# GNN layer kernel: source-index load ordering in the first propagation sweep, and the exponent range in the cross-partition softmax carry

A Trainium2 kernel in raw Bass, reviewed for correctness before it was run.

## The reference

~~~python
import numpy as np
import jax
import jax.numpy as jnp
def _softmax(x, axis=-1):
    return jax.nn.softmax(x, axis=axis)
def _gelu(x):
    return jax.nn.gelu(x, approximate=True)
def _silu(x):
    return jax.nn.silu(x)
def _sigmoid(x):
    return jax.nn.sigmoid(x)
def _layernorm(x, axis=-1, eps=1e-05):
    m = jnp.mean(x, axis=axis, keepdims=True)
    v = jnp.var(x, axis=axis, keepdims=True)
    return (x - m) / jnp.sqrt(v + eps)
def _scatter_add(tgt, idx, src, axis=0):
    return tgt.at[idx].add(src)
def _segment_sum(src, seg, n):
    return jax.ops.segment_sum(src, seg, n)
kernel_name = 'mk_gnn_preln_d2_gnn_r32_1cb998'
def setup_inputs(seed: int=0):
    np.random.seed(seed)
    _w = jnp.asarray
    def _rec_inputs():
        import jax
        import jax.numpy as jnp
        _gk = jax.random.key(seed)
        x = -0.000202 + 1 * jax.random.normal(jax.random.fold_in(_gk, 1), (50000, 64), jnp.float32)
        src = jax.random.randint(jax.random.fold_in(_gk, 2), (50000,), 0, 50000, jnp.int32)
        dst = jax.random.randint(jax.random.fold_in(_gk, 3), (50000,), 0, 50000, jnp.int32)
        _o = jnp.argsort(dst, stable=True)
        src = src[_o]
        dst = dst[_o]
        edge_attr_16 = 0.000254156 + 0.999948 * jax.random.normal(jax.random.fold_in(_gk, 11), (50000, 16), jnp.float32)
        edge_weight = jax.random.uniform(jax.random.fold_in(_gk, 13), (50000,), jnp.float32, 0.0, 1)
        return (x, src, dst, edge_attr_16, edge_weight)
    x, src, dst, edge_attr_16, edge_weight = _rec_inputs()
    def _L0_gnn_setup():
        import jax, jax.numpy as jnp
        import numpy as np
        NUM_LAYERS = 3
        key = jax.random.key(seed)
        k1, k2, k3 = jax.random.split(key, 3)
        N, D, E = (3125, 64, 1250000)
        emb = jax.random.normal(k1, (N, D), dtype=jnp.float32)
        edge_attr = jax.random.uniform(k2, (E,), dtype=jnp.float32)
        edge_index = jax.random.randint(k3, (2, E), 0, N, dtype=jnp.int64)
        return {'emb': emb, 'edge_attr': edge_attr, 'edge_index': edge_index}
    _L0_gnn_all = _L0_gnn_setup()
    _L0_gnn_in = {k: v for k, v in _L0_gnn_all.items() if k in ()}
    del _L0_gnn_all
    def _L1_gnn_setup():
        import jax, jax.numpy as jnp
        import numpy as np
        N, E, D, ED = (50000, 25000, 64, 16)
        H1 = 2 * D + ED
        def _forward(x, edge_weights, W_att1, b_att1, W_att2, b_att2, W_lin, b_lin, W_ih, b_ih, W_hh, b_hh, edge_idx):
            num_nodes = x.shape[0]
            src = edge_idx[0]
            dst = edge_idx[1]
            lin_x = x @ W_lin.T + b_lin
            feat = jnp.concatenate([x[src], edge_weights, x[dst]], axis=1)
            h = jax.nn.relu(feat @ W_att1.T + b_att1)
            scores = (h @ W_att2.T + b_att2)[:, 0]
            m = jax.ops.segment_max(scores, src, num_segments=num_nodes)
            e = jnp.exp(scores - m[src])
            denom = jax.ops.segment_sum(e, src, num_segments=num_nodes)
            alpha = e / denom[src]
            msg = jax.ops.segment_sum(alpha[:, None] * lin_x[dst], src, num_segments=num_nodes)
            gi = x @ W_ih.T + b_ih
            gh = msg @ W_hh.T + b_hh
            i_r, i_z, i_n = jnp.split(gi, 3, axis=1)
            h_r, h_z, h_n = jnp.split(gh, 3, axis=1)
            r = jax.nn.sigmoid(i_r + h_r)
            z = jax.nn.sigmoid(i_z + h_z)
            n = jnp.tanh(i_n + r * h_n)
            new_h = (1.0 - z) * n + z * msg
            deg = jax.ops.segment_sum(jnp.ones_like(scores), src, num_segments=num_nodes)
            return jnp.where(deg[:, None] > 0, new_h, x)
        key = jax.random.key(seed)
        ks = jax.random.split(key, 16)
        s = 0.05
        inp = {'x': jax.random.normal(ks[0], (N, D), jnp.float32), 'edge_idx': jax.random.randint(ks[1], (2, E), 0, N, jnp.int64), 'edge_weights': jax.random.normal(ks[2], (E, ED), jnp.float32), 'W_att1': jax.random.normal(ks[3], (H1, H1), jnp.float32) * s, 'b_att1': jnp.zeros((H1,), jnp.float32), 'W_att2': jax.random.normal(ks[4], (1, H1), jnp.float32) * s, 'b_att2': jnp.zeros((1,), jnp.float32), 'W_lin': jax.random.normal(ks[5], (D, D), jnp.float32) * s, 'b_lin': jnp.zeros((D,), jnp.float32), 'W_ih': jax.random.normal(ks[6], (3 * D, D), jnp.float32) * s, 'b_ih': jnp.zeros((3 * D,), jnp.float32), 'W_hh': jax.random.normal(ks[7], (3 * D, D), jnp.float32) * s, 'b_hh': jnp.zeros((3 * D,), jnp.float32)}
        return inp
    _L1_gnn_all = _L1_gnn_setup()
    _L1_gnn_in = {k: v for k, v in _L1_gnn_all.items() if k in ('W_att1', 'b_att1', 'W_att2', 'b_att2', 'W_lin', 'b_lin', 'W_ih', 'b_ih', 'W_hh', 'b_hh')}
    del _L1_gnn_all
    return {'x': x, 'src': src, 'dst': dst, 'edge_attr_16': edge_attr_16, 'edge_weight': edge_weight, 'L1_gnn_W_att1': _L1_gnn_in['W_att1'], 'L1_gnn_b_att1': _L1_gnn_in['b_att1'], 'L1_gnn_W_att2': _L1_gnn_in['W_att2'], 'L1_gnn_b_att2': _L1_gnn_in['b_att2'], 'L1_gnn_W_lin': _L1_gnn_in['W_lin'], 'L1_gnn_b_lin': _L1_gnn_in['b_lin'], 'L1_gnn_W_ih': _L1_gnn_in['W_ih'], 'L1_gnn_b_ih': _L1_gnn_in['b_ih'], 'L1_gnn_W_hh': _L1_gnn_in['W_hh'], 'L1_gnn_b_hh': _L1_gnn_in['b_hh']}
def reference(x, src, dst, edge_attr_16, edge_weight, L1_gnn_W_att1, L1_gnn_b_att1, L1_gnn_W_att2, L1_gnn_b_att2, L1_gnn_W_lin, L1_gnn_b_lin, L1_gnn_W_ih, L1_gnn_b_ih, L1_gnn_W_hh, L1_gnn_b_hh):
    import jax
    import jax.numpy as jnp
    def _L0_gnn_ref(emb, edge_attr, edge_index):
        import jax, jax.numpy as jnp
        import numpy as np
        NUM_LAYERS = 3
        N = emb.shape[0]
        src, dst = (edge_index[0], edge_index[1])
        deg = jax.ops.segment_sum(edge_attr, dst, num_segments=N)
        dinv = jnp.where(deg > 0, jax.lax.rsqrt(deg), 0.0)
        w = dinv[src] * edge_attr * dinv[dst]
        alpha = jnp.float32(1.0 / (NUM_LAYERS + 1))
        x = emb
        out = x * alpha
        for _ in range(NUM_LAYERS):
            msgs = x[src] * w[:, None]
            x = jax.ops.segment_sum(msgs, dst, num_segments=N)
            out = out + x * alpha
        return out
    def _L1_gnn_ref(x, edge_idx, edge_weights, W_att1, b_att1, W_att2, b_att2, W_lin, b_lin, W_ih, b_ih, W_hh, b_hh):
        import jax, jax.numpy as jnp
        import numpy as np
        N, E, D, ED = (50000, 25000, 64, 16)
        H1 = 2 * D + ED
        def _forward(x, edge_weights, W_att1, b_att1, W_att2, b_att2, W_lin, b_lin, W_ih, b_ih, W_hh, b_hh, edge_idx):
            num_nodes = x.shape[0]
            src = edge_idx[0]
            dst = edge_idx[1]
            lin_x = x @ W_lin.T + b_lin
            feat = jnp.concatenate([x[src], edge_weights, x[dst]], axis=1)
            h = jax.nn.relu(feat @ W_att1.T + b_att1)
            scores = (h @ W_att2.T + b_att2)[:, 0]
            m = jax.ops.segment_max(scores, src, num_segments=num_nodes)
            e = jnp.exp(scores - m[src])
            denom = jax.ops.segment_sum(e, src, num_segments=num_nodes)
            alpha = e / denom[src]
            msg = jax.ops.segment_sum(alpha[:, None] * lin_x[dst], src, num_segments=num_nodes)
            gi = x @ W_ih.T + b_ih
            gh = msg @ W_hh.T + b_hh
            i_r, i_z, i_n = jnp.split(gi, 3, axis=1)
            h_r, h_z, h_n = jnp.split(gh, 3, axis=1)
            r = jax.nn.sigmoid(i_r + h_r)
            z = jax.nn.sigmoid(i_z + h_z)
            n = jnp.tanh(i_n + r * h_n)
            new_h = (1.0 - z) * n + z * msg
            deg = jax.ops.segment_sum(jnp.ones_like(scores), src, num_segments=num_nodes)
            return jnp.where(deg[:, None] > 0, new_h, x)
        return _forward(x, edge_weights, W_att1, b_att1, W_att2, b_att2, W_lin, b_lin, W_ih, b_ih, W_hh, b_hh, edge_idx)
    edge_index = jnp.stack([src, dst])
    h = jnp.maximum(_layernorm(x, axis=-1), 0.0)
    x = x + _L0_gnn_ref(h, edge_weight, edge_index)
    h = jnp.maximum(_layernorm(x, axis=-1), 0.0)
    x = x + _L1_gnn_ref(h, edge_index, edge_attr_16, L1_gnn_W_att1, L1_gnn_b_att1, L1_gnn_W_att2, L1_gnn_b_att2, L1_gnn_W_lin, L1_gnn_b_lin, L1_gnn_W_ih, L1_gnn_b_ih, L1_gnn_W_hh, L1_gnn_b_hh)
    return x
_drawn_inputs = setup_inputs
def setup_inputs(seed=0):
    import zlib
    import numpy as np
    out = dict(_drawn_inputs(seed))
    spreads = {'L1_gnn_b_att1': (0.0, 0.8),
     'L1_gnn_b_lin': (0.0, 0.285),
     'L1_gnn_b_ih': (0.0, 0.297),
     'L1_gnn_b_hh': (0.0, 0.573)}
    factors = {'edge_attr_16': 8.0, 'L1_gnn_W_att1': 8.0, 'L1_gnn_W_att2': 8.0, 'L1_gnn_W_hh': 3.42}
    for name, (base, spread) in spreads.items():
        noise = np.random.default_rng([zlib.crc32(name.encode()), seed]).standard_normal(out[name].shape)
        drawn = base * np.exp(spread * noise) if base else spread * noise
        out[name] = jnp.asarray(drawn.astype(out[name].dtype))
    for name, factor in factors.items():
        out[name] = (out[name] * factor).astype(out[name].dtype)
    return out
~~~

## The kernel before

This version produced NaN or inf:

~~~text
NonfiniteError: dt.float32@cols_set+12:[[40, 128], [1, 4]]_acted has 4 nonfinite elements, 0.78125%
~~~

Parts that the change does not touch are left out, as marked.

~~~python
from contextlib import ExitStack
import concourse.bass as bass
from concourse import mybir
F32 = mybir.dt.float32
I32 = mybir.dt.int32
U32 = mybir.dt.uint32
ALU = mybir.AluOpType
ACT = mybir.ActivationFunctionType
AX = mybir.AxisListType
P = 128
N = 50000
E = 50000
D = 64
ED = 16
H1 = 2 * D + ED
J = 392
NP = P * J
B = 7
NB = J // B
IT = NB // 2
FULL = N // J
REST = N - FULL * J
ROW_FIX = NP
ROW_ZERO = NP + P
ROWS = NP + 2 * P
PAD_KEY = 60000
OOB = 1000000.0
BIG = 1.0e30
TINY = 2.0 ** -116
EXP_MIN = -200.0
EPS = 1e-5
SORT = P * 512
SORT0 = SORT - NP
def build(nc, x, src, dst, edge_attr, edge_weight, W_att1, b_att1, W_att2, b_att2, W_lin, b_lin,
          W_ih, b_ih, W_hh, b_hh, out):
    with ExitStack() as ctx:
        def sb(name, shape, dt=F32):
            return ctx.enter_context(nc.sbuf_tensor(name, shape, dt))
        def sem(name):
            return ctx.enter_context(nc.semaphore(name))
        def dram(name, shape, dt=F32):
            return nc.dram_tensor(name, shape, dt, kind="Internal").ap()
# ... lines 43 to 90 left out
        ones = sb("ones", [P, P])
        cols = sb("cols", [P, 40])
        pos = m_all[:, 0:J]
        fixrow = sb("fixrow", [P, 1])
# ... lines 95 to 104 left out
        G = [sb(f"G{h}", [P, B * 128]) for h in range(2)]
        V = [sb(f"V{h}", [P, B * (D + 1)]) for h in range(2)]
        zrow = V[1][:, :]
        R = [sb(f"R{h}", [P, B * (D + 1)]) for h in range(2)]
        O = [sb(f"O{h}", [P, B * (D + 2)]) for h in range(2)]
        O2 = [sb(f"O2{h}", [P, B * D]) for h in range(2)]
        F = sb("F", [P, D + 1])
# ... lines 112 to 139 left out
        ps = [ctx.enter_context(nc.psum_tensor(f"ps{k}", [P, 512], F32)) for k in range(8)]
# ... lines 141 to 143 left out
        consts = sem("consts")
        ld_dst, ld_src, ld_ew, ld_x = sem("ld_dst"), sem("ld_src"), sem("ld_ew"), sem("ld_x")
        ld_ea, ld_key, ld_w, ld_node, ld_sorted = sem("ld_ea"), sem("ld_key"), sem("ld_w"), sem("ld_node"), sem("ld_sorted")
        zeroed = sem("zeroed")
# ... lines 148 to 183 left out
        SW = [Sweep(f"l{k}") for k in range(3)]
# ... lines 185 to 195 left out
        last_out = sem("last_out")
        C_C, C_IN, C_DEND, C_G0S, C_CS, C_NBC, C_NBG, C_MCI, C_MCO, C_ME, C_X0, C_X1, C_T0, C_T1, C_T2, C_T3, C_E0 = range(17)
        def col(k):
            return cols[:, k:k + 1]
        def at(tile, b, w=1, n=B):
            return tile[:, bass.ds(b * (n * w), n * w)]
        gates = [big[:, h * B * 5 * D:(h + 1) * B * 5 * D].rearrange("p (i w) -> p i w", w=5 * D) for h in range(2)]
        banks = [psH[0], psH[1], psH[2], psE]
        ED_PARTS = [(0, 14), (28, 5), (38, 4), (46, 5)]
        block = ctx.enter_context(nc.Block())
        @block.sync
        def _(sp):
# ... lines 208 to 217 left out
            load(ew, 0, edge_weight, 1, ld_ew)
            load(src_i, 0, src, 1, ld_src)
            sp.dma_start(kx[0:96, :], src[0:96 * 512].rearrange("(p j) -> p j", j=512)).then_inc(ld_key, 16)
            sp.dma_start(kx[96:97, :], src[96 * 512:97 * 512].rearrange("(p j) -> p j", j=512)).then_inc(ld_key, 16)
# ... lines 222 to 328 left out
        def _(pool):
            def gather(dst_ap, table, idx, bound, s):
                pool.indirect_dma_start(out=dst_ap, out_offset=None, in_=table,
                                        in_offset=bass.IndirectOffsetOnAxis(ap=idx, axis=0),
                                        bounds_check=bound, oob_is_err=False).then_inc(s, 16)
            def scatter(table, src_ap, idx, bound, s):
                pool.indirect_dma_start(out=table, out_offset=bass.IndirectOffsetOnAxis(ap=idx, axis=0), in_=src_ap,
                                        in_offset=None, bounds_check=bound, oob_is_err=False).then_inc(s, 16)
            pool.memset(ident[:, :], 0.0).then_inc(consts, 1)
            pool.iota(lin_i[:, :], pattern=[[1, 512]], base=0, channel_multiplier=512).then_inc(consts, 1)
# ... lines 339 to 389 left out
                            if k == 0:
                                gather(G[h][:, w * i:w * i + w], t_h, st[h][:, i:i + 1], NP - 1, s.g[h])
                            else:
                                gather(G[h][:, w * i:w * i + w], t_u[k - 1], st[h][:, i:i + 1], ROWS - 1, s.g[h])
                edge_part(k + 1)
            for h in range(2):
                pool.wait_ge(SW[2].s[h], 16 * IT)
            pool.wait_ge(fix_stored[2], 16)
            with pool.Fori(0, IT) as t:
                for h in range(2):
                    pool.wait_ge(nu_staged, 2 * t + h + 1)
                    pool.sem_inc(order, 1)
                    for i in range(B):
                        gather(G[h][:, D * i:D * i + D], t_u[2], st[h][:, i:i + 1], ROWS - 1, nu_g[h])
            for h in range(2):
                pool.wait_ge(nu_s[h], 32 * IT)
            pool.wait_ge(zeroed, 16 * (NB + 3))
            def at_gather(b, h):
                pool.wait_ge(at_staged, 2 * b + 2)
                pool.sem_inc(order, 1)
                for i in range(B):
                    gather(G[h][:, P * i:P * i + D], t_h2, st[h][:, i:i + 1], NP - 1, at_g[h])
                    gather(G[h][:, P * i + D:P * i + P], t_h2, st[h][:, B + i:B + i + 1], NP - 1, at_g[h])
            def at_scatter(b, h):
                w = D + 1
                pool.wait_ge(at_ss, b + 1)
                pool.wait_ge(at_r, 7 * b + 8)
                pool.sem_inc(order, 1)
                for i in range(B):
                    scatter(t_msg, R[h][:, w * i:w * i + w], sst[h][:, i:i + 1], NP - 1, at_s[h])
            at_gather(0, 0)
            with pool.Fori(0, IT - 1) as t:
                at_gather(2 * t + 1, 1)
                at_scatter(2 * t, 0)
                at_gather(2 * t + 2, 0)
                at_scatter(2 * t + 1, 1)
            at_gather(NB - 1, 1)
            at_scatter(NB - 2, 0)
            at_scatter(NB - 1, 1)
            pool.wait_ge(fix_ready[3], 2)
            scatter(t_msg, fixr[:, :], fix_i[:, :], NP - 1, fix_stored[3])
        @block.scalar
        def _(act):
            S = nc.scalar
            def stage(b, h, lists, s):
                for k, lst in enumerate(lists):
                    S.copy(st[h][:, k * B:k * B + B], at(lst, b)).then_inc(s, 1)
            act.wait_ge(sq_ask, 1)
            S.activation(tile_d[:, 0:J], tile_b[:, 0:J], ACT.Sqrt).then_inc(sq_given, 1)
            act.wait_ge(place_ready, 1)
            with act.Fori(0, IT) as t:
                for h in range(2):
                    act.wait_ge(ps_s[h], 16 * B * t)
                    S.copy(st[h][:, 0:B], at(dsts_i, 2 * t + h)).then_inc(ps_staged, 1)
                    S.copy(sv[h][:, :], at(place_v, 2 * t + h, 2)).then_inc(ps_staged, 1)
            act.wait_ge(sq_ask, 2)
            S.activation(tile_d[:, 0:J], tile_b[:, 0:J], ACT.Sqrt).then_inc(sq_given, 1)
            act.wait_ge(w_step, 1)
            S.copy(rhs1[:, 0:P], psH[0][:, 0:P]).then_inc(w_copied, 1)
            S.copy(rhs1[:, P:H1], psH[0][:, P:H1]).then_inc(w_copied, 1)
            S.copy(w1e[:, :], psH[1][0:ED, 0:H1]).then_inc(w_copied, 1)
            S.copy(whhT[:, :], psH[2][0:D, 0:3 * D]).then_inc(w_copied, 1)
            S.copy(rhs_n[0:D, 0:3 * D], psE[0:D, 0:3 * D]).then_inc(w_copied, 1)
            act.wait_ge(w_step, 2)
            S.copy(rhs_n[D:P, 0:2 * D], psH[0][D:P, 0:2 * D]).then_inc(w_copied, 1)
            S.copy(rhs_n[D:P, 3 * D:4 * D], psH[0][D:P, 2 * D:3 * D]).then_inc(w_copied, 1)
            S.copy(rhs_n[D:P, 4 * D:5 * D], psH[1][D:P, 0:D]).then_inc(w_copied, 1)
            S.copy(hrow[0:1, :], psH[2][0:1, 0:3 * D]).then_inc(w_copied, 1)
            act.wait_ge(node_ready, 1)
            with act.Fori(0, IT) as t:
                for h in range(2):
                    act.wait_ge(tw_s[h], 32 * t)
                    for i in range(B):
                        c = (2 * t + h) * B + i
                        S.activation(O[h][:, i * (D + 2):i * (D + 2) + D], big[:, bass.ds(c * D, D)], ACT.Relu,
                                     bias=shift[:, bass.ds(c, 1)], scale=rstd[:, bass.ds(c, 1)]).then_inc(tw_h, 1)
            def edge_part(k):
                b0, n = ED_PARTS[k]
                for h in range(2):
                    S.copy(st[h][:, 0:B], perm_i[:, (b0 + h) * B:(b0 + h + 1) * B]).then_inc(ed_staged, 1)
                def take(b, h, more):
                    act.wait_ge(ed_g[h], 8 * B * (b + 2 - h))
                    S.copy(at(edge_s, b, ED + 1), G[h][:, 0:B * (ED + 1)]).then_inc(ed_c, 1)
                    if more:
                        act.wait_ge(ed_c, b + 1)
                        S.copy(st[h][:, 0:B], at(perm_i, b + 2)).then_inc(ed_staged, 1)
                with act.Fori(0, n - 1) as t:
                    for h in range(2):
                        take(b0 + 2 * t + h, h, True)
                for h in range(2):
                    take(b0 + 2 * n - 2 + h, h, False)
            for k in range(3):
                s = SW[k]
                lst = src_i if k == 0 else row_i
                w = D + 2 if k == 0 else D
                if k == 0:
                    for h in range(2):
                        act.wait_ge(ed_g[h], 16 * B * ED_PARTS[0][1])
                    act.wait_ge(ed_c, 2 * ED_PARTS[0][1])
                    act.wait_ge(tw_x, NB)
                S.copy(st[0][:, 0:B], lst[:, 0:B]).then_inc(s.staged, 1)
                S.copy(st[1][:, 0:B], lst[:, B:2 * B]).then_inc(s.staged, 1)
                act.sem_inc(s.x, 14)
                with act.Fori(0, IT) as t:
                    for h in range(2):
                        b = 2 * t + h
                        if k == 0:
                            act.wait_ge(sw_small, 4 * b + 1)
                            S.activation(q7[h][1][:, :], q7[h][0][:, :], ACT.Sqrt).then_inc(sw_sq, 1)
                            act.wait_ge(sw_w, b + 1)
                            for i in range(B):
                                c = b * B + i
                                S.activation(big[:, bass.ds(c * D, D)], G[h][:, w * i:w * i + D], ACT.Copy,
                                             scale=w_e[:, bass.ds(c, 1)]).then_inc(s.v, 1)
                        act.wait_ge(s.v, 7 * b + 7)
                        act.wait_ge(s.g[h], 16 * B * (t + 1))
                        S.copy(st[h][:, 0:B], at(lst, b + 2)).then_inc(s.staged, 1)
                        act.wait_ge(s.s[h], 16 * t)
                        for i in range(B):
                            c = b * B + i
                            act.wait_ge(s.r, 7 * b + i + 2)
                            S.activation(O[h][:, D * i:D * i + D], R[h][:, D * i:D * i + D], ACT.Copy,
                                         scale=dinv[:, bass.ds(c, 1)]).then_inc(s.x, 1)
                act.wait_ge(s.staged, NB + 2)
                edge_part(k + 1)
            act.wait_ge(nodes_listed, 1)
            S.copy(st[0][:, 0:B], node_i[:, 0:B]).then_inc(nu_staged, 1)
            S.copy(st[1][:, 0:B], node_i[:, B:2 * B]).then_inc(nu_staged, 1)
            with act.Fori(0, IT) as t:
                for h in range(2):
                    b = 2 * t + h
                    act.wait_ge(nu_d, 16 * b + 1)
                    act.wait_ge(nu_g[h], 16 * B * (t + 1))
                    S.copy(st[h][:, 0:B], at(node_i, b + 2)).then_inc(nu_staged, 1)
                    act.wait_ge(nu_d, 16 * b + 14)
                    S.activation(q7[h][5][:, :], q7[h][4][:, :], ACT.Sqrt).then_inc(nu_q, 1)
                    act.wait_ge(nu_d, 16 * b + 16)
                    act.wait_ge(nu_s[h], 32 * t)
                    for i in range(B):
                        S.activation(R[h][:, D * i:D * i + D], V[h][:, D * i:D * i + D], ACT.Relu,
                                     bias=q7[h][1][:, i:i + 1], scale=q7[h][0][:, i:i + 1]).then_inc(nu_h, 1)
            def stage_at(b, h):
                for k, lst in enumerate((srcs_i, dsts_i)):
                    S.copy(st[h][:, k * B:k * B + B], at(lst, b)).then_inc(at_staged, 1)
            act.wait_ge(at_d, 1)
            act.wait_ge(nu_staged, NB + 2)
            for h in range(2):
                act.wait_ge(nu_g[h], 16 * B * IT)
                stage_at(h, h)
            with act.Fori(0, IT) as t:
                for h in range(2):
                    b = 2 * t + h
                    ea = at(edge_s, b, ED + 1).rearrange("p (j w) -> p j w", w=ED + 1)[:, :, 0:ED]
                    S.copy(ea7[h][:, :].rearrange("p (j w) -> p j w", w=ED), ea).then_inc(at_ea, 1)
                    act.wait_ge(at_t, 3 * b + 1)
                    S.copy(ftS[h][:, 0:512], psT[0][:, :]).then_inc(at_c, 1)
                    act.wait_ge(at_t, 3 * b + 2)
                    S.copy(ftS[h][:, 512:B * P], psT[1][:, 0:B * P - 512]).then_inc(at_c, 1)
                    act.wait_ge(at_t, 3 * b + 3)
                    S.copy(eaT[h][:, :], psE[0:B * ED, 0:P]).then_inc(at_c, 1)
                    act.wait_ge(at_d, 7 * b + 7)
                    S.activation(e14[h][:, :], q14[h][:, :], ACT.Exp).then_inc(at_e, 1)
                    act.wait_ge(at_e, b + 1)
                    for i in range(B):
                        S.activation(V[h][:, i * (D + 1):i * (D + 1) + D], G[h][:, i * P + D:i * P + P], ACT.Copy,
                                     scale=e14[h][:, B + i:B + i + 1]).then_inc(at_v, 1)
                    act.wait_ge(at_s[h], 16 * B * t)
                    S.copy(sst[h][:, :], at(scat_i, b)).then_inc(at_ss, 1)
                    act.wait_ge(at_v, 7 * b + 7)
                    act.wait_ge(at_g[h], 32 * B * (t + 1))
                    stage_at(b + 2, h)
            act.wait_ge(sq_ask, 3)
            S.activation(cols[:, C_E0:C_E0 + 4], cols[:, C_T0:C_T0 + 4], ACT.Exp).then_inc(sq_given, 1)
            with act.Fori(0, IT) as t:
                for h in range(2):
                    b = 2 * t + h
                    act.wait_ge(gr_d, 10 * b + 3)
                    for i in range(B):
                        S.activation(G[h][:, i * P + D:i * P + P], V[h][:, i * (D + 1):i * (D + 1) + D], ACT.Copy,
                                     scale=q7[h][1][:, i:i + 1]).then_inc(gr_u, 1)
                    act.wait_ge(gr_t, 2 * b + 1)
                    S.copy(ftS[h][:, 0:512], psT[0][:, :]).then_inc(gr_c, 1)
                    act.wait_ge(gr_t, 2 * b + 2)
                    S.copy(ftS[h][:, 512:B * P], psT[1][:, 0:B * P - 512]).then_inc(gr_c, 1)
                    pre = gates[h]
                    act.wait_ge(gr_p, 7 * b + 14)
                    S.activation(pre[:, :, 0:2 * D], pre[:, :, 0:2 * D], ACT.Sigmoid).then_inc(gr_a, 1)
                    act.wait_ge(gr_d, 10 * b + 5)
                    S.activation(pre[:, :, 2 * D:3 * D], pre[:, :, 2 * D:3 * D], ACT.Tanh).then_inc(gr_a, 1)
        @block.tensor
        def _(pe):
            T = nc.tensor
            turn = [0]
            def asked():
                turn[0] += 1
                pe.wait_ge(ask, turn[0])
            pe.wait_ge(consts, 6)
            asked()
            T.transpose(psC[0:1, 0:P], tile_d[:, J - 1:J], ident[:, :])
            T.transpose(psC[0:1, P:2 * P], col(C_C), ident[:, :]).then_inc(given, 1)
            asked()
# ... lines 591 to 619 left out
            with pe.Fori(0, IT) as t:
                for h in range(2):
# ... lines 622 to 632 left out
                    for i in range(B):
                        o = psH[i // 3][:, (i % 3) * H1:(i % 3 + 1) * H1]
                        if i % 3 == 0:
                            pe.wait_ge(at_sc, 7 * b + min(i + 3, B))
                        T.matmul(o, ftS[h][:, i * P:(i + 1) * P], rhs1[:, :], start=True, stop=False)
                        T.matmul(o, eaT[h][:, :], rhs_e[:, i * H1:(i + 1) * H1], start=False, stop=False)
# ... lines 639 to 668 left out
        def _(dve):
# ... lines 670 to 697 left out
            def runs(key, end):
# ... lines 699 to 701 left out
                link(v.memset(tc[:, 0:1], 0.0))
                link(v.tensor_tensor_scan(td, tc, tc, 0.0, ALU.max, ALU.max))
                link(v.tensor_scalar(tc, td, -1.0, 1.0, ALU.mult, ALU.add))
                link(v.tensor_tensor(end, tc, tb, ALU.mult))
# ... lines 706 to 712 left out
            dve.wait_ge(place_set, 16)
            link(v.tensor_scalar(td, pos[:, :], fixrow[:, 0:1], None, ALU.subtract))
            link(v.tensor_tensor(td, td, end_d[:, :], ALU.mult))
            link(v.tensor_tensor(pl[:, :, 0], pos[:, :], td, ALU.subtract))
# ... lines 717 to 724 left out
            dve.sem_inc(place_ready, 1)
            link(v.tensor_scalar(tb, pl[:, :, 1], TINY, None, ALU.max))
            dve.sem_inc(sq_ask, 1)
            link(v.tensor_scalar(cbc[:, :], ones[:, 0:D + 1], col(C_C), None, ALU.mult))
            exchange()
            link(v.tensor_copy(cT[:, :], psC[0:D + 1, 0:P]))
# ... lines 731 to 744 left out
            link(v.scalar_tensor_tensor(out=sx[0][:, :].bitcast(I32), in0=kx[:, :], scalar=128.0,
                                        in1=sx[1][:, :].bitcast(I32), op0=ALU.add, op1=ALU.add))
            link(v.tensor_scalar(u1, u0, 16, None, ALU.logical_shift_left))
            link(v.tensor_tensor(u0, u1, lin, ALU.bitwise_or))
            link(v.tensor_scalar(mask[:, :], lin, 1, None, ALU.logical_shift_right))
            link(v.tensor_tensor(gray[:, :], lin, mask[:, :], ALU.bitwise_xor))
            def flip(k):
                s, d = (sx[cur[0]][:, :].bitcast(U32), sx[1 - cur[0]][:, :].bitcast(U32))
                link(v.tensor_scalar(mask[:, :], (gray if k else lin_i)[:, :], 31 - max(k, 1), 0x80000000,
                                     ALU.logical_shift_left, ALU.bitwise_and))
                link(v.tensor_tensor(d, s, mask[:, :], ALU.bitwise_xor))
                cur[0] ^= 1
            def compare(bit):
                a = sx[cur[0]][:, :].rearrange("p (a t s) -> p a t s", t=2, s=1 << bit)
                o = sx[1 - cur[0]][:, :].rearrange("p (a t s) -> p a t s", t=2, s=1 << bit)
                steps[0] += 2
                v.tensor_tensor(o[:, :, 0, :], a[:, :, 0, :], a[:, :, 1, :], ALU.min).then_inc(dv, 1)
                v.tensor_tensor(o[:, :, 1, :], a[:, :, 0, :], a[:, :, 1, :], ALU.max).then_inc(dv, 1)
                dve.wait_ge(dv, steps[0])
                cur[0] ^= 1
# ... lines 765 to 793 left out
            hi, lo = tile_a[:, :].bitcast(U32), tile_b[:, :].bitcast(U32)
            link(v.tensor_scalar(hi, packed, 16, None, ALU.logical_shift_right))
            link(v.tensor_scalar(lo, packed, 0xFFFF, None, ALU.bitwise_and))
            link(v.tensor_scalar(perm_i[:, 0:J], lo[:, 1:J + 1], float(E), None, ALU.min))
            link(v.tensor_scalar(tile_c[:, :], hi, 32768.0, -256.0, ALU.is_ge, ALU.mult))
            link(v.scalar_tensor_tensor(out=key_s[:, :], in0=hi, scalar=-128.0, in1=tile_c[:, :], op0=ALU.add, op1=ALU.add))
            link(v.tensor_scalar(srcs_i[:, 0:J], key_s[:, 1:J + 1], float(NP - 1), None, ALU.min))
            runs(key_s, end_s[:, :])
            link(v.tensor_scalar(start_s[:, :], ta, -BIG, None, ALU.mult))
            link(v.tensor_scalar(col(C_G0S), ta[:, 0:1], -1.0, 1.0, ALU.mult, ALU.add))
            link(v.tensor_tensor(col(C_CS), tc[:, J - 1:J], col(C_G0S), ALU.mult))
# ... lines 805 to 834 left out
            for i in range(B):
                pass
            link(v.tensor_tensor(nrow[0:1, 0:3 * D], brow[0:1, 0:3 * D], brow[0:1, 0:3 * D], ALU.max))
            link(v.tensor_tensor(hrow[0:1, :], hrow[0:1, :], brow[0:1, 3 * D:6 * D], ALU.add))
            link(v.tensor_tensor(nrow[0:1, 0:2 * D], nrow[0:1, 0:2 * D], hrow[0:1, 0:2 * D], ALU.add))
# ... lines 840 to 872 left out
            for k in range(3):
# ... lines 874 to 883 left out
                with dve.Fori(0, IT) as t:
                    for h in range(2):
                        b = 2 * t + h
                        dve.wait_ge(s.g[h], 16 * B * (t + 1))
                        if k == 0:
                            gv = G[h][:, 0:B * w].rearrange("p (i w) -> p i w", w=w)
                            v.tensor_scalar(q7[h][0][:, :], gv[:, :, D + 1], TINY, None, ALU.max).then_inc(sw_small, 1)
                            v.tensor_copy(at(row_i, b), gv[:, :, D]).then_inc(sw_small, 1)
                            v.scalar_tensor_tensor(out=q7[h][2][:, :], in0=gv[:, :, D + 1], scalar=0.0, in1=at(ew, b),
# ... lines 893 to 931 left out
                link(v.scalar_tensor_tensor(out=fixr[:, 0:D], in0=psC[:, P:P + D], scalar=keep_d[:, 0:1], in1=F[:, 0:D],
                                            op0=ALU.mult, op1=ALU.add))
                link(v.tensor_scalar(fixr[:, 0:D], fixr[:, 0:D], col(C_DEND), None, ALU.mult))
                dve.sem_inc(fix_ready[k], 1)
            dve.wait_ge(SW[2].x, 14 + J)
            nv = node_v[:, :].rearrange("p (j w) -> p j w", w=2)
            link(v.tensor_copy(node_i[:, 0:J], nv[:, :, 0]))
            dve.sem_inc(nodes_listed, 1)
            dve.sem_inc(nu_h, 14)
            with dve.Fori(0, IT) as t:
                for h in range(2):
                    b = 2 * t + h
                    dve.wait_ge(nu_g[h], 16 * B * (t + 1))
                    dve.wait_ge(nu_l[h], 16 * (t + 1))
                    dve.wait_ge(nu_s[h], 32 * t)
                    dve.wait_ge(nu_h, 14 * t + 7 * h + 7)
                    count = [0]
                    def step(ins):
                        count[0] += 1
                        ins.then_inc(nu_d, 1)
                        dve.wait_ge(nu_d, 16 * b + count[0])
                    step(v.scalar_tensor_tensor(out=V[h][:, 0:B * D], in0=G[h][:, 0:B * D], scalar=0.25,
                                                in1=O2[h][:, :], op0=ALU.mult, op1=ALU.add))
                    for i in range(B):
                        v.bn_stats(st6[h][:, i * 6:(i + 1) * 6], V[h][:, i * D:(i + 1) * D]).then_inc(nu_d, 1)
                    count[0] += B
                    dve.wait_ge(nu_d, 16 * b + count[0])
                    q = q7[h]
                    norm(st6[h][:, :].rearrange("p (i w) -> p i w", w=6), q[2][:, :], q[3][:, :], q[0][:, :], q[4][:, :], step)
                    dve.wait_ge(nu_q, b + 1)
                    step(v.reciprocal(q[0][:, :], q[5][:, :]))
                    step(v.scalar_tensor_tensor(out=q[1][:, :], in0=q[2][:, :], scalar=-0.5, in1=q[0][:, :],
                                                op0=ALU.mult, op1=ALU.mult))
            dve.wait_ge(ed_c, NB)
            dve.wait_ge(nu_h, 14 + J)
            for h in range(2):
                dve.wait_ge(nu_s[h], 32 * IT)
            link(v.memset(F[:, :], 0.0))
            link(v.memset(m_all[:, 0:1], -BIG))
            v.memset(R[1][:, (B - 1) * (D + 1):B * (D + 1)], 0.0).then_inc(at_r, 1)
            v.tensor_scalar(dsts_i[:, 0:J], er[:, :, ED], float(NP - 1), None, ALU.min).then_inc(at_d, 1)
            dve.sem_inc(at_sc, 7)
            dve.wait_ge(w_done, 2)
            dve.wait_ge(pads, 5)
            with dve.Fori(0, IT) as t:
                for h in range(2):
                    b = 2 * t + h
                    w = D + 1
                    for i in range(B):
                        if i % 3 == 0:
                            dve.wait_ge(at_h, 7 * b + min(i + 3, B))
                        v.scalar_tensor_tensor(out=hh[h][i], in0=psH[i // 3][:, (i % 3) * H1:(i % 3 + 1) * H1],
                                               scalar=0.0, in1=w2bc[:, :], op0=ALU.max, op1=ALU.mult,
                                               accum_out=score[h][:, i:i + 1]).then_inc(at_sc, 1)
                    dve.wait_ge(at_sc, 7 * b + 14)
                    count = [1]
                    def step(ins):
                        count[0] += 1
                        ins.then_inc(at_d, 1)
                        dve.wait_ge(at_d, 7 * b + count[0])
                    sc, mp = q7[h][0][:, :], q7[h][1][:, :]
                    m_new, m_old = m_all[:, bass.ds(b * B + 1, B)], at(m_all, b)
                    step(v.tensor_scalar(sc, score[h][:, :], b2c[:, 0:1], None, ALU.add))
                    step(v.tensor_tensor_scan(m_new, at(start_s, b), sc, m_all[:, bass.ds(b * B, 1)], ALU.add, ALU.max))
                    step(v.tensor_tensor(mp, at(start_s, b), m_old, ALU.add))
                    step(v.tensor_tensor(q14[h][:, 0:B], mp, m_new, ALU.subtract))
                    step(v.tensor_tensor(q14[h][:, B:2 * B], sc, m_new, ALU.subtract))
                    step(v.tensor_scalar(q14[h][:, :], q14[h][:, :], EXP_MIN, None, ALU.max))
                    dve.wait_ge(at_e, b + 1)
                    vv = V[h][:, :].rearrange("p (i w) -> p i w", w=w)
                    step(v.tensor_copy(vv[:, :, D], e14[h][:, B:2 * B]))
                    dve.wait_ge(at_s[h], 16 * B * t)
                    def finish(i):
                        c = b * B + i
                        dve.wait_ge(at_r, c + 2)
                        dve.wait_ge(at_f, c)
                        v.scalar_tensor_tensor(out=F[:, :], in0=R[h][:, i * w:(i + 1) * w],
                                               scalar=end_s[:, bass.ds(c, 1)], in1=F[:, :], op0=ALU.mult,
                                               op1=ALU.add).then_inc(at_f, 1)
                    for i in range(B):
                        c = b * B + i
                        prev = R[h][:, (i - 1) * w:i * w] if i else R[1 - h][:, (B - 1) * w:B * w]
                        dve.wait_ge(at_v, c + 1)
                        dve.wait_ge(at_r, c + 1)
                        v.scalar_tensor_tensor(out=R[h][:, i * w:(i + 1) * w], in0=prev, scalar=e14[h][:, i:i + 1],
                                               in1=V[h][:, i * w:(i + 1) * w], op0=ALU.mult,
                                               op1=ALU.add).then_inc(at_r, 1)
                        if i:
                            finish(i - 1)
                    finish(B - 1)
            dve.wait_ge(at_r, J + 1)
            dve.wait_ge(at_f, J)
            link(v.memset(row1[:, 0:1], -BIG))
            exchange()
            link(v.tensor_copy(row2[0:1, 0:P], psC[0:1, P:2 * P]))
            link(v.tensor_tensor_scan(row1[:, 1:P + 1], row2[0:1, 0:P], psC[0:1, 0:P], -BIG, ALU.add, ALU.max))
            exchange()
            link(v.tensor_copy(cols[:, C_MCI:C_MCI + 2], psC[:, 2 * P:2 * P + 2]))
            link(v.scalar_tensor_tensor(out=ta, in0=end_s[:, :], scalar=1.0, in1=m_all[:, 1:J + 1], op0=ALU.mult,
                                        op1=ALU.mult, accum_out=col(C_ME)))
            link(v.tensor_tensor(col(C_X0), col(C_MCI), col(C_NBG), ALU.add))
            link(v.tensor_tensor(col(C_X1), col(C_ME), col(C_X0), ALU.max))
            link(v.tensor_tensor(col(C_T0), col(C_MCI), col(C_MCO), ALU.subtract))
            link(v.tensor_tensor(col(C_T1), m_all[:, J:J + 1], col(C_MCO), ALU.subtract))
            link(v.tensor_tensor(col(C_T2), col(C_X0), col(C_X1), ALU.subtract))
            link(v.tensor_tensor(col(C_T3), col(C_ME), col(C_X1), ALU.subtract))
            link(v.tensor_scalar(cols[:, C_T0:C_T0 + 4], cols[:, C_T0:C_T0 + 4], EXP_MIN, None, ALU.max))
            dve.sem_inc(sq_ask, 1)
            dve.wait_ge(sq_given, 3)
            link(v.tensor_tensor(col(C_X0), col(C_CS), col(C_E0), ALU.mult))
            link(v.tensor_scalar(cbc[:, :], ones[:, 0:D + 1], col(C_X0), None, ALU.mult))
            link(v.tensor_scalar(V[0][:, 0:D + 1], R[1][:, (B - 1) * (D + 1):B * (D + 1)], col(C_E0 + 1), None, ALU.mult))
            exchange()
            link(v.tensor_copy(cT[:, :], psC[0:D + 1, P:2 * P]))
            link(v.tensor_tensor_scan(co[:, 1:P + 1], cT[:, :], psC[0:D + 1, 0:P], 0.0, ALU.mult, ALU.add))
            exchange()
            dve.wait_ge(fix_stored[2], 16)
            link(v.tensor_scalar(F[:, :], F[:, :], col(C_E0 + 3), None, ALU.mult))
            v.scalar_tensor_tensor(out=fixr[:, :], in0=psC[:, 2 * P:2 * P + D + 1], scalar=col(C_E0 + 2), in1=F[:, :],
                                   op0=ALU.mult, op1=ALU.add).then_inc(fix_ready[3], 2)
            dve.wait_ge(w_done, 3)
            dve.sem_inc(gr_p, 7)
            with dve.Fori(0, IT) as t:
                for h in range(2):
                    b = 2 * t + h
                    q = q7[h]
                    dve.wait_ge(gr_l[h], 48 * (t + 1))
                    count = [0]
                    def step(ins):
                        count[0] += 1
                        ins.then_inc(gr_d, 1)
                        dve.wait_ge(gr_d, 10 * b + count[0])
                    den = V[h][:, :].rearrange("p (i w) -> p i w", w=D + 1)[:, :, D]
                    step(v.tensor_scalar(q[0][:, :], den, 0.5, None, ALU.max))
                    step(v.tensor_scalar(q[2][:, :], den, 0.0, None, ALU.is_gt))
                    step(v.reciprocal(q[1][:, :], q[0][:, :]))
                    g = gates[h]
                    for i in range(B):
                        dve.wait_ge(gr_m, 7 * b + i + 1)
                        v.tensor_tensor(g[:, i, :], banks[i % 4][:, 0:5 * D], bias_n[:, :], ALU.add).then_inc(gr_p, 1)
                    dve.wait_ge(gr_a, 2 * b + 1)
                    r, z, n, hn, m = (g[:, :, k * D:(k + 1) * D] for k in range(5))
                    step(v.tensor_tensor(hn, hn, r, ALU.mult))
                    step(v.tensor_tensor(n, n, hn, ALU.add))
                    dve.wait_ge(gr_a, 2 * b + 2)
                    h2 = G[h][:, :].rearrange("p (i w) -> p i w", w=P)[:, :, 0:D]
                    step(v.tensor_tensor(m, m, n, ALU.subtract))
                    step(v.tensor_tensor(m, m, z, ALU.mult))
                    step(v.tensor_tensor(n, n, h2, ALU.subtract))
                    step(v.tensor_tensor(m, m, n, ALU.add))
                    step(v.tensor_tensor(m, m, q[2][:, :].unsqueeze(2).to_broadcast([P, B, D]), ALU.mult))
                    dve.wait_ge(gr_s[h], 48 * t)
                    o = O[h][:, 0:B * D].rearrange("p (i w) -> p i w", w=D)
                    v.tensor_tensor(o, m, h2, ALU.add).then_inc(gr_x, 1)
                    dve.wait_ge(gr_x, b + 1)
                    v.tensor_tensor(O[h][:, 0:B * D], O[h][:, 0:B * D], O2[h][:, :], ALU.add).then_inc(gr_o, 1)
_INS = ["x", "src", "dst", "edge_attr_16", "edge_weight", "L1_gnn_W_att1", "L1_gnn_b_att1", "L1_gnn_W_att2",
        "L1_gnn_b_att2", "L1_gnn_W_lin", "L1_gnn_b_lin", "L1_gnn_W_ih", "L1_gnn_b_ih", "L1_gnn_W_hh", "L1_gnn_b_hh"]
def kernel(**inputs):
    import numpy as _np
    import concourse.bacc as _bacc
    from concourse import mybir as _mybir
    from concourse.bass_utils import run_bass_kernel_spmd as _run
    nc = _bacc.Bacc("TRN2", target_bir_lowering=False, num_devices=1)
    arrays, args = {}, []
    for name in _INS:
        a = _np.ascontiguousarray(inputs[name])
        arrays[f"in_{name}_dram"] = a
        args.append(nc.dram_tensor(f"in_{name}_dram", a.shape, _mybir.dt.from_np(a.dtype), kind="ExternalInput").ap())
    out = nc.dram_tensor("out_0_dram", (N, D), F32, kind="ExternalOutput").ap()
    build(nc, *args, out)
    r = _run(nc, [arrays], core_ids=[0])
    return r.results[0]["out_0_dram"]
~~~

## The change

The kernel runs two pre-norm graph layers on edges sorted by node and split over 128 partitions. The attention softmax is a running-max scan inside each partition, followed by a carry across partitions whose rescale factors come from one `Exp` over four columns. This version bounds those four exponents to the range from `EXP_MIN` to 0, so that a factor for a carry that is dropped cannot overflow. It also makes the scalar engine wait for the `src_i` load before the first sweep copies index lists from it.

~~~diff
--- before.py
+++ after.py
@@ -486,8 +486,9 @@
                     for h in range(2):
                         act.wait_ge(ed_g[h], 16 * B * ED_PARTS[0][1])
                     act.wait_ge(ed_c, 2 * ED_PARTS[0][1])
                     act.wait_ge(tw_x, NB)
+                    act.wait_ge(ld_src, 48)
                 S.copy(st[0][:, 0:B], lst[:, 0:B]).then_inc(s.staged, 1)
                 S.copy(st[1][:, 0:B], lst[:, B:2 * B]).then_inc(s.staged, 1)
                 act.sem_inc(s.x, 14)
                 with act.Fori(0, IT) as t:
@@ -1034,9 +1035,9 @@
             link(v.tensor_tensor(col(C_T0), col(C_MCI), col(C_MCO), ALU.subtract))
             link(v.tensor_tensor(col(C_T1), m_all[:, J:J + 1], col(C_MCO), ALU.subtract))
             link(v.tensor_tensor(col(C_T2), col(C_X0), col(C_X1), ALU.subtract))
             link(v.tensor_tensor(col(C_T3), col(C_ME), col(C_X1), ALU.subtract))
-            link(v.tensor_scalar(cols[:, C_T0:C_T0 + 4], cols[:, C_T0:C_T0 + 4], EXP_MIN, None, ALU.max))
+            link(v.tensor_scalar(cols[:, C_T0:C_T0 + 4], cols[:, C_T0:C_T0 + 4], EXP_MIN, 0.0, ALU.max, ALU.min))
             dve.sem_inc(sq_ask, 1)
             dve.wait_ge(sq_given, 3)
             link(v.tensor_tensor(col(C_X0), col(C_CS), col(C_E0), ALU.mult))
             link(v.tensor_scalar(cbc[:, :], ones[:, 0:D + 1], col(C_X0), None, ALU.mult))
~~~

## The check

The check is the build for the chip, then a run in the instruction-level simulator with its race detector on. The run must end, and the outputs must be finite and agree with the reference within bounds. The ways it can end:

A. it passes
B. a data race: two accesses to the same memory (SBUF, PSUM or DRAM) that nothing orders, a PSUM bank conflict among them
C. a semaphore race: a wait that different increments can meet, or an increment or clear that is not ordered with a wait and can change what the wait sees
D. deadlock or hang: instructions wait on each other for ever, whether the build finds the cycle, the simulator stops, or the run times out
E. NaN or inf turns up in an output or on the way
F. wrong values: finite, but they differ from the reference by more than the check allows
G. a read of memory that was never written or still holds another tile's data, or an access out of bounds
H. the build refuses the kernel: no space, an operand or instruction that the hardware rules do not allow, or a check of the builder such as low-precision accumulation
I. the chip stops the program with an error

## The review, before the run

**The earlier NaN/inf.** `C_T0` is column 12, so the failing activation is the `Exp` over `C_T0..C_T3`.
- `C_T1` cannot be positive, because the scan makes the carry-out at least `m_all[:, J]`.
- `C_T2` and `C_T3` subtract `C_X1 = max(C_ME, C_X0)`, so neither is positive.
- `C_T0 = C_MCI - C_MCO` is sure to be at most 0 only when the run continues through the whole partition.
- When a partition holds a run start, `row2` should carry about -1e30. `C_MCO` is then the local last maximum, and `C_T0` is a difference of two unrelated scores.

With `edge_attr_16`, `W_att1` and `W_att2` each scaled by 8, the score spread is roughly 40, so a difference above 88 happens in a few percent of 127 boundaries. Four bad elements of 512 fits this.

**The clamp.** `EXP_MIN, 0.0, ALU.max, ALU.min` follows the argument order already used in `tensor_scalar(tc, td, -1.0, 1.0, ALU.mult, ALU.add)`. It changes only a positive `C_T0`. There `C_CS` should be 0, being `tc[:, J-1]` times `C_G0S`, so `C_X0 = 0 * 1 = 0` where it used to be 0 times inf. Legitimate factors stay unchanged. The clamp is still linked before `sem_inc(sq_ask, 1)`, and the third `sq_ask` and `sq_given` counts are untouched.

**Other exponentials.** In the batch loop, `q14` is `mp - m_new` and `sc - m_new`. `m_new` is the maximum of exactly those two, so both are at most 0.

**The new wait.** `act.wait_ge(ld_src, 48)` sits outside the Fori and runs once, when `k == 0`, the only sweep with `lst = src_i`. It precedes both initial copies and all staging in the loop. It hangs if `load` makes only two DMAs, for a total of 32. The body of `load` is not shown.

127 full partitions is a prime count. The Trainium skill's "DMA: Bandwidth & Descriptors" says such a transfer runs on one engine. The author already cuts `kx` into 96 rows and 1 row of 97. A split of the 127 rows plus the 216-element tail gives three DMAs and 48. If 48 is the full total, there is no partial-count ambiguity. SP issues this load early without needing this wait, so it makes no cycle. This place deserves the least trust.

**Code after the old stopping point.**
- `co` scan, `fixr` and `F`: all factors lie in [0, 1], and each step before the last `fixr` write is linked or goes through `exchange()`. The fix scatter waits `fix_ready[3] >= 2`, met by `then_inc(fix_ready[3], 2)`.
- `V[0]` reuse: DVE has waited `at_r` and `at_f` to the end, and ACT's writes are covered by `at_v`.
- `gr_d`: three steps before the gates and seven after make 10 per batch. ACT's waits at `10*b + 3` and `10*b + 5` match.
- `gr_p` starts at 7 and grows by 7, so `7*b + 14` is the full batch. `gr_a` grows by 2 per batch.
- The denominator is floored at 0.5, the mask is `den > 0`, and `h + mask*(n + z*(m-n) - h) + x` matches the reference.

**Attention loop counts.**
- `at_d` is 1 plus 7 per batch, and the `Exp` wait `7*b + 7` falls after the clamp step.
- 14 gathers of 16 equal `32*B`, and the seven scatters match `16*B*t`.
- `at_r` is 1 plus 7 per batch, matching Pool's `7*b + 8`.
- A `G` slot is gathered again only after `stage_at`, which follows the PE and ACT reads.

**What remains open.** The SP loads and stores, the PE waits on `gr_p` and `gr_c`, and the writer of the `src_i` padding are not shown. A race or mismatch in the last stage could still lie there, since the earlier run stopped before it.

A 0.70, B 0.09, C 0.02, D 0.07, E 0.03, F 0.06, G 0.01, H 0.01, I 0.01

Forecast: A

## The result

The version passed the check.

## Why

The earlier run fixes the place of the trouble. It reported `dt.float32@cols_set+12:[[40, 128], [1, 4]]_acted has 4 nonfinite elements, 0.78125%`. In the list ending in `range(17)`, `C_T0` is 12. The only activation shown with that operand is `S.activation(cols[:, C_E0:C_E0 + 4], cols[:, C_T0:C_T0 + 4], ACT.Exp)`, and four of 4 × 128 = 512 elements is 0.78125%.

**The clamp.** Of the four arguments, only `C_T0` has no upper bound.
- `C_T2` and `C_T3` subtract `C_X1`, the maximum of `C_X0` and `C_ME`.
- `C_T1` subtracts `C_MCO`. The row scan ends in `ALU.max` against what appears to be the transposed last maximum, so this difference is not positive.
- `C_T0` is `C_MCI` minus `C_MCO`. If a run starts inside the partition, the carry is pushed down by about 1e30 and the two numbers belong to different runs. The difference can then be large and positive, and `Exp` overflows.

In that case the factor is not needed. `C_CS` is `tc[:, J-1]` times `C_G0S`, which is 1 only if no run starts in the partition. With `EXP_MIN, 0.0, ALU.max, ALU.min` the factor is at most 1, and `C_CS * C_E0` is 0 × 1 instead of 0 × inf. Where the carry does pass through, `C_MCO` is at least `C_MCI`, so `min` with 0 changes nothing.

Three slips would have broken it (not run). With the two operations exchanged and their constants left in place, every argument would become 0. A ceiling below 0 would scale genuine carries. A clamp placed between `dve.sem_inc(sq_ask, 1)` and `dve.wait_ge(sq_given, 3)` would race with the `Exp`.

**The per-batch exponentials.** They need no ceiling. `m_new` is the maximum of `mp` and `sc`, and `q14` holds `mp - m_new` and `sc - m_new`.

**The added wait.** `act.wait_ge(ld_src, 48)` runs once, in the branch for `k == 0`, where `lst` is `src_i`. The run ended, so the semaphore reached 48. Had the loads given only 32, the scalar engine would have waited for ever (not run). The pass does not show that the wait was needed: the earlier run reached the carry `Exp`, well past this place, and stopped on the nonfinite values, not on a race.

**The attention slots.**
- `R[h]` is rewritten after `dve.wait_ge(at_s[h], 16 * B * t)`: seven scatters of 16 per earlier trip.
- `at_r` is 1 plus 7 per batch, and Pool waits for `7 * b + 8`.
- `e14[h]` and `V[h]` are rewritten two batches later. By then `finish` has waited for each recurrence step through `at_r`.

**The gate stage.** The earlier run stopped before it, so only this pass decides it. `gr_d` grows by 3 + 2 + 5 = 10 per batch, matching the waits at `10 * b + 3` and `10 * b + 5`. `gr_p` starts at 7, so `7 * b + 14` is a whole batch.

**Not settled.** The two edits were run together. No print gives the overflowing arguments, their column, or the full `ld_src` total. The lines that fill `C_NBC` and `C_NBG`, the first lines of `runs`, which fill `tc`, and the transposes behind the `exchange()` calls of the attention carry, are left out, so that part of the account follows names and use.

## On a chip

The code also issues `scatter(t_msg, fixr[:, :], fix_i[:, :], NP - 1, fix_stored[3])` after the last attention scatters with only `fix_ready[3]` waited for at that point. The skill's "DMA: Bandwidth & Descriptors" says that sharing a queue does not order two DMAs, so this is safe on a chip only if the index lists name different rows or an omitted wait orders them; nothing shown settles which.

## The review in hindsight

The forecast was right, and the deciding step was this: "`C_CS` should be 0, being `tc[:, J-1]` times `C_G0S`, so `C_X0 = 0 * 1 = 0` where it used to be 0 times inf." It asked whether the clamp hides a wrong number or bounds a factor that is multiplied away. It also checked that the other exponentials need no ceiling.

The new wait was rightly named as the least trusted place. Three DMAs were inferred from the prime count of 127 rows and from the way `kx` is cut. The pass bears out that 48 is reached, though not the inferred split.

One real flaw is that "the score spread is roughly 40" is given without working. It can be estimated from the scales: about 0.4 for both attention weights and 8 for the edge features give a spread of about 40. The differences at partition boundaries are between running maxima, so "a few percent" remained a guess.

## What to carry to other kernels

When a softmax is carried across segments, check each exponent for an upper bound separately in the case where a flag later multiplies the factor by zero, because 0 × inf is NaN. A ceiling of 0 is safe only if every genuine exponent is already at most 0; show that from the maximum that is subtracted. When a wait is added on a load's semaphore, count the DMAs behind it, since a threshold above their total hangs. A run that stops at one fault says nothing about the stages after it.
